# A change to a kernel

A Trainium2 kernel in raw Bass. Each change is traced through the code before it is run; then its result is given, and at the end why.

## The inputs

From the reference program:

~~~python
kernel_name = 'mk_gnn_preln_d4_gnn_r8_4cb9cf'
~~~

The reference program's inputs, by name, type and shape:

~~~text
x: float32 [1250, 512]
src: int32 [20000]
dst: int32 [20000]
edge_attr_8: float32 [20000, 8]
node_vec1: float32 [1250, 1]
L0_gnn_f_w1: float32 [64, 16]
L0_gnn_f_b1: float32 [16]
L0_gnn_f_w2: float32 [16, 16]
L0_gnn_f_b2: float32 [16]
L0_gnn_s1_w: float32 [4, 16, 512]
L0_gnn_s1_b: float32 [4, 512]
L0_gnn_b1_w: float32 [4, 16, 512]
L0_gnn_b1_b: float32 [4, 512]
L0_gnn_wq: float32 [4, 512, 512]
L0_gnn_bq: float32 [4, 512]
L0_gnn_wk: float32 [4, 512, 512]
L0_gnn_bk: float32 [4, 512]
L0_gnn_wv: float32 [4, 512, 512]
L0_gnn_bv: float32 [4, 512]
L0_gnn_wo: float32 [4, 512, 512]
L0_gnn_bo: float32 [4, 512]
L0_gnn_s2_w: float32 [4, 16, 512]
L0_gnn_s2_b: float32 [4, 512]
L0_gnn_b2_w: float32 [4, 16, 512]
L0_gnn_b2_b: float32 [4, 512]
L0_gnn_m_w1: float32 [4, 512, 512]
L0_gnn_m_b1: float32 [4, 512]
L0_gnn_m_w2: float32 [4, 512, 512]
L0_gnn_m_b2: float32 [4, 512]
L1_gnn_W1_0: float32 [512, 512]
L1_gnn_W1_1: float32 [512, 512]
L1_gnn_b1: float32 [512]
L1_gnn_gamma: float32 [512]
L1_gnn_beta: float32 [512]
L1_gnn_W2_0: float32 [512, 512]
L1_gnn_W2_1: float32 [512, 512]
L1_gnn_b2: float32 [512]
L2_gnn_Wq: float32 [512, 512]
L2_gnn_bq: float32 [512]
L2_gnn_Wk: float32 [512, 512]
L2_gnn_bk: float32 [512]
L2_gnn_Wv: float32 [512, 512]
L2_gnn_bv: float32 [512]
L2_gnn_Wo: float32 [512, 512]
L2_gnn_bo: float32 [512]
L2_gnn_ln_att_g: float32 [512]
L2_gnn_ln_att_b: float32 [512]
L2_gnn_ln_ff_g: float32 [512]
L2_gnn_ln_ff_b: float32 [512]
L2_gnn_W1: float32 [1024, 512]
L2_gnn_b1: float32 [1024]
L2_gnn_W2: float32 [512, 1024]
L2_gnn_b2: float32 [512]
L3_gnn_W1: float32 [512, 256]
L3_gnn_b1: float32 [256]
L3_gnn_W2: float32 [256, 512]
L3_gnn_b2: float32 [512]
~~~

## The kernel

This version passes the check below. Parts that the changes do not touch are left out, as marked.

~~~python
import numpy as np
import concourse.bass as bass
from concourse import mybir
# ... lines 4 to 9 stand in the diff
ACT = mybir.ActivationFunctionType
AX = mybir.AxisListType
N, D, E = 1250, 512, 20000
P, NT = 125, 10
KC = D // 128
EC = E // P
G = 8
NG = EC // G
BH = 8
LAYERS = 4
CHUNKS = [(0, 500), (500, 500), (1000, 250)]
# ... lines 21 to 24 left out
SK = 111
# ... lines 26 to 33 left out
class At:
    def __init__(self, base, per=0, layer=None):
        self.base, self.per, self.layer = base, per, layer
    def value(self, k):
        return self.base + k if self.layer is None else self.layer * self.per + (self.base + k)
def wait(eng, sem, at, k=0):
    if at.layer is not None:
        assert at.base + k > 0, "a loop's wait must be positive in its first turn"
    if at.base + k > 0:
        eng.wait_ge(sem, at.value(k))
def build(nc, A):
    ctx = ExitStack()
# ... lines 46 to 51 stand in the diff
            top[0] += words
            assert top[0] <= WORDS, top[0]
            return a
        def view(at, rows, *shape):
            ap = arena[0:rows, at:at + int(np.prod(shape))]
            if len(shape) == 2:
                ap = ap.rearrange("p (a b) -> p a b", a=shape[0])
            if len(shape) == 3:
                ap = ap.rearrange("p (a b c) -> p a b c", a=shape[0], b=shape[1])
            return ap
        aX, aV = region(NT * D), region(NT * D)
        aT1, aT2, aT3 = region(KC * N), region(KC * N), region(KC * N)
        aP, aPT, aLC = region(2 * N), region(2 * N), region(2 * N)
        aW = region(4 * KC * D)
        aR = region(BH * N)
        aO = region(D)
        SMALL = 1500
        X = view(aX, P, NT, D)
        V = view(aV, P, NT, D)
        T1 = view(aT1, 128, KC, N)
        T2 = view(aT2, 128, KC, N)
        T3 = view(aT3, 128, KC, N)
        H8 = view(aT2, 128, 2 * KC, N)
        DENSE = view(aT3, P, NT, N)
        LC = view(aLC, P, 2, N)
        PR = view(aP, P, 2, N)
        PT = view(aPT, P, 2, NT * P)
        W = view(aW, 128, 4, KC * D)
# ... lines 80 to 86 stand in the diff
        CWH, CWM = [view(r + k * D, SK, D).bitcast(BF16) for k in range(2)]; r += 2 * D
# ... lines 88 to 97 stand in the diff
            s[0] += int(np.prod(shape))
# ... lines 99 to 101 left out
        COLB, QBS = small(128, 12), small(128, 4)
# ... lines 103 to 107 left out
        BSEL = small(SK, 64).bitcast(BF16)[:, 0:P]
# ... lines 109 to 143 left out
        banks = ctx.enter_context(nc.psum_tensor("banks", [128, 8, 512], F32))
        def bank(b, rows=P, n=512):
            return banks[0:rows, b, 0:n]
# ... lines 147 to 163 left out
        names = """ends_in edges_in noise_in zero_ready cnt_zeroed neg_ready bia_cleared bia_cleared_late keyc_ready keyc_out keyb_in0 keyb_in1
            consts_ready gmax_ready gmax_all shift_ready exp_ready eq_ready eqd_ready grp_sum sums_out idx_ready
            counted lsum_ready lse_log lse_ready gathered mrg_diff mrg_exp mrg_log mrg_ready scattered
            lc_pre lc_log lc_ready phase_ready emb_ready emb_mm emb_act cond_mm cond_built cond_parts conds_clear
            conds_in cwr_in cws_ready
# ... lines 169 to 205 stand in the diff
        stage("dense", dense_in=16, dense_ready=NT)
        stage("prop1", grp_done=12, out_a=6, out_d=6)
# ... lines 208 to 221 stand in the diff
        stage("r3", w0_in=16, grp_done=NT, out_a=NT // 2, out_d=NT // 2)
        stage("ct", c_in0=8 * NT, c_in1=8 * NT, ct_done=NT, dense_ready=NT)
# ... lines 224 to 226 left out
        per = {n: sum(a.get(n, 0) for _, a in timeline[order.index("loop"):order.index("end")]) for n in names}
        def at(name, layer=None):
            k = order.index(name)
            inside = order.index("loop") < k < order.index("end")
            assert inside == (layer is not None), name
            def get(sem):
                base = sum(a.get(sem, 0) for _, a in timeline[:k])
                if inside:
                    return At(base, per[sem], layer)
                return At(base + (LAYERS - 1) * per[sem] * (k >= order.index("end")))
            return get
        def grp_free(eng, t, g, alternate=True):
            if g < 4:
                return
            if not alternate:
                wait(eng, S["out_a"], t("out_a"), g - 3)
            elif g % 2 == 0:
                wait(eng, S["out_a"], t("out_a"), (g - 4) // 2 + 1)
            else:
                wait(eng, S["out_d"], t("out_d"), (g - 4) // 2 + 1)
        @block.sync
        def _(sp):
            def load(dst, src, name):
                sp.dma_start(dst, src).then_inc(S[name], 16)
# ... lines 251 to 265 left out
            def loop_wait(name, at_, k=0):
                wait(sp, S[name], at_, k)
                sp.sem_inc(S["sp_passed"], 1)
# ... lines 269 to 282 left out
            for g in range(NG):
# ... lines 284 to 288 left out
                if g == 1:
# ... lines 290 to 292 left out
                    sp.wait_ge(S["neg_ready"], 1)
                if g >= 2:
# ... lines 295 to 323 stand in the diff
                    wait(sp, S["x_upd"], t("x_upd"), i - 1)
# ... lines 325 to 332 left out
            sp.wait_ge(S["dinv_ready"], 1)
            with nc.allow_non_contiguous_dma(reason="ten words of each partition, 5 KB in all"):
# ... lines 335 to 340 stand in the diff
                load(xs_rows[i], X[:, i, :], "x_saved")
            wait(sp, S["gb_used"], At(0), 1)
# ... lines 343 to 350 stand in the diff
            wait(sp, S["yT_out"], t("yT_out"))
            wait(sp, S["out_a"], t("out_a"))
            wait(sp, S["out_d"], t("out_d"))
            sp.wait_ge(S["scattered"], 16 * EC)
# ... lines 355 to 360 left out
            wait(sp, S["max_ready"], t("max_ready"), BH * NT)
            load(W[:, 3, :], A["w2"][3], "w3_in")
# ... lines 363 to 374 stand in the diff
            for i in range(NT):
                if i >= 2:
                    wait(sp, S["x_upd"], t("x_upd"), i - 1)
# ... lines 378 to 439 left out
        def _(v):
            mine = [0, None]
            def step(ins):
# ... lines 443 to 449 stand in the diff
                        o = v.bn_stats(BN[:, i, :], src[:, i, :])
# ... lines 451 to 463 left out
                for i in range(NT):
# ... lines 465 to 474 left out
                    else:
                        v.tensor_tensor(y, XN[:, i % 2, :], GB[:, 0, :], ALU.mult).then_inc(S["gate"], 1)
                        wait_gate()
                        if slope is None:
                            v.tensor_tensor(y, y, GB[:, 1, :], ALU.add).then_inc(S["y_ready"], 1)
                        else:
# ... lines 481 to 492 stand in the diff
                        o = v.tensor_tensor(dst[:, i, :], dst[:, i, :], bank(i % 4), ALU.add)
                    else:
                        o = v.tensor_copy(dst[:, i, :], bank(i % 4))
                    o.then_inc(S["x_upd"], 1)
# ... lines 497 to 502 stand in the diff
            def residual(t, stats=True):
                for i in range(NT):
                    wait(v, S[f"res_in{i % 2}"], t(f"res_in{i % 2}"), 16 * (i // 2 + 1))
                    v.tensor_tensor(X[:, i, :], X[:, i, :], Y[:, i % 2, :], ALU.add).then_inc(S["x_upd"], 1)
                    if i:
                        wait(v, S["x_upd"], t("x_upd"), i)
# ... lines 509 to 515 stand in the diff
                for j, (a, n) in enumerate(CHUNKS):
                    for which, dst in ((0, T2), (1, T3)):
                        for m in range(KC):
                            if g % 2:
                                wait(v, S["grp_done"], t("grp_done"), g + 1)
                                b = COLB[:, 4 * which + m:4 * which + m + 1]
                                if which == 0:
                                    o = v.tensor_scalar(dst[:, m, a:a + n], bank(g % 4, 128, n), b, scale, ALU.add, ALU.mult)
                                else:
# ... lines 525 to 543 stand in the diff
                    for m in range(chunks):
                        if g % 2:
                            wait(v, S["grp_done"], t("grp_done"), g + 1)
                            v.tensor_copy(dst[:, m, a:a + n], bank(g % 4, 128, n)).then_inc(S["out_d"], 1)
                        g += 1
# ... lines 549 to 557 left out
                v.scalar_tensor_tensor(dst, CWR, PARTM[:, 2:3], dst, ALU.mult, ALU.add).then_inc(S["cws_ready"], 1)
# ... lines 559 to 565 left out
                    v.tensor_scalar(c, c, float(2.0 ** -60), None, ALU.max).then_inc(S["lc_pre"], 1)
                else:
                    wait(v, S["lc_log"], t("lc_log"), i + 1)
                    v.scalar_tensor_tensor(c, c, 1.0e30, c, ALU.mult, ALU.min).then_inc(S["lc_ready"], 1)
# ... lines 570 to 579 left out
            def attention(t, heads, third):
# ... lines 581 to 604 left out
                def take_rows(i):
# ... lines 606 to 613 left out
                    v.tensor_tensor(OS.rearrange("p (h x) -> p h x", h=heads), bank(6 + i % 2).rearrange("p (h x) -> p h x", h=heads),
                                    rd.unsqueeze(2).to_broadcast([P, heads, D // heads]), ALU.mult).then_inc(S["o_ready"], 1)
                if not third:
# ... lines 617 to 623 stand in the diff
                        take_blocks(n - 1)
                    if n >= 2 and (n - 2) % heads == heads - 1:
                        take_rows((n - 2) // heads)
                    if not third and n < steps:
                        i, h = divmod(n, heads)
                        if 1 <= i < NT - 1 and h in (0, 2):
# ... lines 630 to 635 stand in the diff
            v.tensor_copy(DSTG, DSTJ)
            step(v.tensor_copy(KEYC, SRCJ))
            v.scalar_tensor_tensor(KEYC, KEYC, float(N), DSTG, ALU.mult, ALU.add).then_inc(S["keyc_ready"], 1)
# ... lines 639 to 733 left out
            step(v.scalar_tensor_tensor(tmp, tmp, BACK, attr, ALU.add, ALU.subtract))
# ... lines 735 to 740 stand in the diff
                t = at("n1", L)
                wait(v, S["xn_ready"], t("xn_ready"))
# ... lines 743 to 757 stand in the diff
            assert per_gates == GATES_PER_LAYER, per_gates
# ... lines 759 to 767 left out
            v.tensor_scalar(DINV, DEG, 1.0, None, ALU.max).then_inc(S["deg_clip"], 1)
            v.wait_ge(S["deg_sqrt"], 1)
            step(v.reciprocal(DINV, DINV))
            v.tensor_tensor(DINV, DINV, FLAG, ALU.mult).then_inc(S["dinv_ready"], 1)
# ... lines 772 to 775 left out
                v.scalar_tensor_tensor(DENSE[:, i, :], DENSE[:, i, :], DINV[:, i:i + 1], DINVB, ALU.mult, ALU.mult).then_inc(S["dense_ready"], 1)
            take_groups(at("prop1"), T2, KC)
            update(at("conv1"), V, add=False)
            norm(at("mid1"), V, "affine", dst=V, slope=0.01)
# ... lines 780 to 786 stand in the diff
                wait(v, S["xn_ready"], t("xn_ready"), i + 1 - NT)
# ... lines 788 to 799 stand in the diff
            residual(at("res2"))
# ... lines 801 to 804 left out
                v.tensor_scalar(V[:, g, 0:256], bank(g % 4, P, 256), 0.0, None, ALU.max).then_inc(S["out_d"], 1)
# ... lines 806 to 811 left out
                v.tensor_tensor(DENSE[:, i, i * P:(i + 1) * P], DENSE[:, i, i * P:(i + 1) * P], IDENT[0:P, 0:P], ALU.add).then_inc(S["dense_ready"], 1)
# ... lines 813 to 815 left out
            for i in range(NT):
                wait(v, S["upd_done"], t("upd_done"), i + 1)
                step(v.tensor_tensor(X[:, i, :], X[:, i, :], bank(i % 4), ALU.add))
                v.sem_inc(S["x_upd"], 1)
# ... lines 820 to 826 stand in the diff
                if kind == "relu":
# ... lines 828 to 837 left out
                for i in range(NT):
                    if i >= 2:
# ... lines 840 to 851 stand in the diff
                g = 0
                for j, (a, n) in enumerate(CHUNKS):
                    for which, dst in ((0, T2), (1, T3)):
                        for m in range(KC):
                            if g % 2 == 0:
                                wait(act, S["grp_done"], t("grp_done"), g + 1)
                                if which == 0:
                                    o = act.activation(dst[:, m, a:a + n], bank(g % 4, 128, n), ACT.Identity, bias=QBS[:, m:m + 1], scale=scale)
                                else:
                                    o = act.activation(dst[:, m, a:a + n], bank(g % 4, 128, n), ACT.Identity, bias=COLB[:, 4 + m:5 + m])
                                o.then_inc(S["out_a"], 1)
                            g += 1
                for i in range(NT):
                    if g % 2 == 0:
                        wait(act, S["grp_done"], t("grp_done"), g + 1)
                        act.activation(V[:, i, :], bank(g % 4), ACT.Copy).then_inc(S["out_a"], 1)
                    g += 1
            def take_groups(t, dst, chunks, func=ACT.Copy, cols=None, every=False):
                g = 0
                for j, (a, n) in enumerate(CHUNKS):
                    for m in range(chunks):
                        if g % 2 == 0 or every:
                            wait(act, S["grp_done"], t("grp_done"), g + 1)
                            if cols is None:
                                o = act.activation(dst[:, m, a:a + n], bank(g % 4, 128, n), func)
                            else:
# ... lines 878 to 883 stand in the diff
                    wait(act, S["lc_pre"], t("lc_pre"), i + 1)
                    act.activation(LC[:, i % 2, :], LC[:, i % 2, :], ACT.Ln).then_inc(S["lc_log"], 1)
# ... lines 886 to 893 left out
                for n in range(steps + 3):
# ... lines 895 to 900 left out
                    if n < steps:
# ... lines 902 to 905 left out
                        if heads == 4 and 1 <= i < NT - 1 and h == 1:
# ... lines 907 to 916 stand in the diff
            act.wait_ge(S["edges_in"], 16 * 3)
            act.activation(EX, ATTR, ACT.Exp, bias=SHIFT).then_inc(S["exp_ready"], 1)
            for j, (a, n) in enumerate(CHUNKS):
                act.wait_ge(S["emb_mm"], j + 1)
                act.activation(PHASE[0:CD, 1, a:a + n], bank(4 + j, CD, n), ACT.Silu, bias=FB[:, 0:1]).then_inc(S["emb_act"], 1)
# ... lines 922 to 945 stand in the diff
            norm(at("pre3"), X, "relu")
# ... lines 947 to 952 left out
        def _(pe):
# ... lines 954 to 980 left out
            def project(out, w, m, a, n, k=KC, width=D, src=T1):
                for c in range(k):
                    o = pe.matmul(out, w[:, c * width + m * 128:c * width + (m + 1) * 128], src[:, c, a:a + n], start=(c == 0), stop=(c == k - 1))
                return o
            def rows_of(out, i, parts, row, n=D):
                first = True
                for src, w, k in parts:
                    for c in range(k):
# ... lines 989 to 1011 stand in the diff
                per_chunk = 128 // dh
# ... lines 1013 to 1047 left out
                for n in range(steps + 2):
# ... lines 1049 to 1051 left out
                        turn_rows((n - 2) // heads)
                    if n < steps:
# ... lines 1054 to 1071 stand in the diff
                for j, (a, n) in enumerate(CHUNKS):
# ... lines 1073 to 1081 left out
            for g in range(NG):
# ... lines 1083 to 1092 left out
                if g == 0:
                    for j, (a, n) in enumerate(CHUNKS):
                        pe.wait_ge(S["emb_act"], j + 1)
                        pe.matmul(bank(4 + j, CD, n), FW2, PHASE[0:CD, 1, a:a + n], start=True, stop=True).then_inc(S["cond_mm"], 1)
            pe.wait_ge(S["sums_out"], NG)
            pe.wait_ge(S["conds_in"], 16 * (len(STACK) + 1))
# ... lines 1099 to 1119 stand in the diff
            wait(pe, S["x_upd"], t("x_upd"))
# ... lines 1121 to 1134 left out
            wait(pe, S["yT_out"], t("yT_out"))
            wait(pe, S["w2_in"], t("w2_in"), 16)
            wait(pe, S["w3_in"], t("w3_in"), 16)
# ... lines 1138 to 1144 stand in the diff
            wait(pe, S["cws_ready"], t("cws_ready"))
            wait(pe, S["oT_out"], t("oT_out"))
            wait(pe, S["t_out_d"], t("t_out_d"))
# ... lines 1148 to 1159 stand in the diff
            wait(pe, S["cws_ready"], t("cws_ready"))
            wait(pe, S["yT_out"], t("yT_out"))
# ... lines 1162 to 1188 left out
def kernel(**inputs):
# ... lines 1190 to 1194 left out
    def parts(w):
        *lead, k, m = w.shape
        w = w.reshape(*lead, k // 128, 128, m)
        return np.moveaxis(w, -3, -2).reshape(*lead, 128, k // 128 * m)
    def cols(b):
        return np.moveaxis(b.reshape(*b.shape[:-1], -1, 128), -1, -2)
    src, dst = f["src"].reshape(P, EC), f["dst"].reshape(P, EC)
    L0, L1, L2, L3 = (lambda n, k=k: f[f"L{k}_gnn_{n}"] for k in range(4))
    def stacked(weights=None, *biases):
# ... lines 1204 to 1207 left out
        row = np.concatenate(biases)
# ... lines 1209 to 1220 left out
    arr = {
        "x": f["x"],
        "src_pc": src, "dst_pc": dst,
        "src_cp": np.ascontiguousarray(src.T).reshape(P, EC), "dst_cp": np.ascontiguousarray(dst.T).reshape(P, EC),
# ... lines 1225 to 1231 stand in the diff
        "l1_gamma": L1("gamma").reshape(1, D), "l1_beta": L1("beta").reshape(1, D),
# ... lines 1233 to 1240 left out
    A = {k: nc.dram_tensor("in_" + k, a.shape, _mybir.dt.from_np(a.dtype), kind="ExternalInput").ap() for k, a in arr.items()}
    A["out"] = nc.dram_tensor("out", (N, D), _mybir.dt.float32, kind="ExternalOutput").ap()
# ... lines 1243 to 1245 left out
~~~

## The check

Each version is built for the chip and then run in the instruction-level simulator with its race detector on. The run must end, and the outputs must be finite and agree with the reference within bounds. A version can fail by a data race, a semaphore race, a deadlock, NaN or inf, wrong values, a read of memory that it has not written, or a refusal by the build. The simulator fills memory that was never written with NaN and refuses most reads of bytes that still belong to an earlier tile.

## Change 1, to the kernel above

~~~diff
--- before.py
+++ after.py
@@ -4,6 +4,7 @@
 from contextlib import ExitStack
 F32 = mybir.dt.float32
 BF16 = mybir.dt.bfloat16
+F32R = mybir.dt.float32r
 I32 = mybir.dt.int32
 U32 = mybir.dt.uint32
 ALU = mybir.AluOpType
@@ -46,6 +47,7 @@
     with ctx:
         WORDS = 53200
         arena = ctx.enter_context(nc.sbuf_tensor("arena", [128, WORDS], F32))
+        arena_start = nc.sbuf_base - 4 * WORDS
         top = [0]
         def region(words):
             a = top[0]
@@ -80,7 +82,7 @@
         BIA = [view(aLC, P, N, BH), view(aR, P, N, BH)]
         CR = view(aW + 2 * KC * D, P, 2, N)
         OS = view(aO, P, D)
-        r = aR
+        r = aR + 904
         CONDS = view(r, SK, N // 2).bitcast(BF16)
         DINVB = view(r, P, N); r += N // 2
         CWR = view(r, SK, 2 * D); r += 2 * D
@@ -88,10 +90,25 @@
         CWS = [view(r + k * D, SK, D).bitcast(BF16) for k in range(2)]; r += 2 * D
         XN = view(r, P, 2, D); r += 2 * D
         Y = view(r, P, 2, D); r += 2 * D
-        ATTR = view(r, P, EC * BH); r += EC * BH
-        GB = view(r, P, 2, D); r += 2 * D
+        ATTR = view(r, P, EC * BH)
+        GB = view(r, P, 2, D); r += EC * BH
         NEG = view(r, P, 625); r += 625
         assert r <= aR + BH * N
+        def part(name, at_, words):
+            first = at_ // 8 * 8
+            t = nc.alloc_sbuf_tensor_at(name, [128, at_ - first + words], F32R, offset=arena_start + 4 * first)
+            return t[:, at_ - first:at_ - first + words]
+        def by_chunk(ap):
+            return ap.rearrange("p (c n) -> p c n", c=KC)
+        T1P = [by_chunk(part("T1_high", aT1, KC * N)), by_chunk(part("T1_low", aW + 2 * KC * D, KC * N))]
+        T2P = [[part(f"T2_{which}_{c}", a + c * N, N) for c in range(KC)] for which, a in (("high", aT2), ("low", aT3))]
+        class Weight:
+            def __init__(self, name, raw, high):
+                self.raw = view(raw, 128, KC * D)
+                self.high, self.low = part(name + "_high", high, KC * D), part(name + "_low", raw, KC * D)
+        WQ, WK, WV = [Weight(n, a, a + KC * D) for n, a in (("WQ", aV), ("WK", aW), ("WV", aP))]
+        WO, WU, WD = WK, WQ, WV
+        WU2 = [Weight(f"WU{k}", aP + k * KC * D, aV + k * KC * D) for k in range(2)]
         s = [region(SMALL)]
         def small(rows, *shape):
             v = view(s[0], rows, *shape)
@@ -169,37 +186,37 @@
             x_in res_in0 res_in1 stats_ready std_ready rstd_ready xn_ready cond_ready y_ready yT_ready yT_out
             w0_in w1_in w2_in w3_in col_in gb_in gb_used qbs_ready grp_done out_a out_d upd_done x_upd
             lct_in0 lct_in1 bia_in0 bia_in1 s_done max_ready negmax p_ready t_done t_out_a t_out_d pv_done o_ready oT_done oT_out
-            deg_clip deg_sqrt dinv_ready dinv_out dinv_in dense_in dense_ready x_saved c_in0 c_in1 ct_done
+            deg_clip deg_sqrt dinv_ready dinv_out dinv_in dense_in dense_ready x_saved w4_in w5_in yT_hi oT_hi hi_ready w_ready c_in0 c_in1 ct_done
             final_ready final_out v_step gate sp_passed""".split()
         S = {n: ctx.enter_context(nc.semaphore(n)) for n in names}
         block = ctx.enter_context(nc.Block())
         timeline = []
         def stage(name, **adds):
             timeline.append((name, adds))
-        def norm_stage(name, kind, transposed=True, **more):
+        def norm_stage(name, kind, transposed=True, in_parts=False, **more):
             adds = dict(stats_ready=1, std_ready=1, rstd_ready=1, xn_ready=NT, **more)
             if kind != "relu":
                 adds.update(y_ready=NT)
             if kind == "cond":
                 adds.update(cond_ready=NT)
             if transposed:
-                adds.update(yT_ready=NT, yT_out=NT)
+                adds.update(yT_ready=NT, yT_out=NT, yT_hi=NT * in_parts)
             stage(name, **adds)
         def att_stage(name, heads, **more):
             n = heads * NT
             stage(name, s_done=n, max_ready=n, negmax=n, p_ready=n, t_done=n, t_out_a=n, t_out_d=n, pv_done=n,
                   o_ready=NT, oT_done=NT, oT_out=NT, **more)
-        stage("start", x_in=16 * NT, cws_ready=1)
+        stage("start", x_in=16 * NT, cws_ready=1, w0_in=16, w1_in=16, hi_ready=2, w_ready=2)
         norm_stage("pre0", "relu", transposed=False)
         stage("loop")
-        norm_stage("n1", "cond")
-        stage("qkv", w0_in=16, w1_in=16, w2_in=16, col_in=16, cws_ready=1, qbs_ready=1, grp_done=34, out_a=17, out_d=17)
-        att_stage("att", 4, lct_in0=8 * NT, lct_in1=8 * NT, lc_pre=NT, lc_log=NT, lc_ready=NT, gathered=16 * EC // LAYERS,
+        norm_stage("n1", "cond", in_parts=True)
+        stage("qkv", w2_in=16, hi_ready=1, w_ready=1, col_in=16, cws_ready=1, qbs_ready=1, grp_done=34, out_a=17, out_d=17)
+        att_stage("att", 4, w3_in=16, hi_ready=1, w_ready=1, oT_hi=NT, lct_in0=8 * NT, lct_in1=8 * NT, lc_pre=NT, lc_log=NT, lc_ready=NT, gathered=16 * EC // LAYERS,
                   mrg_diff=NG // LAYERS, mrg_exp=NG // LAYERS, mrg_log=NG // LAYERS, mrg_ready=NG // LAYERS)
-        stage("wo", w3_in=16, upd_done=NT, x_upd=NT)
-        norm_stage("n2", "cond")
-        stage("up", w0_in=16, cws_ready=1, grp_done=12, out_a=6, out_d=6)
-        stage("down", w1_in=16, upd_done=NT, x_upd=NT)
+        stage("wo", w4_in=16, w5_in=16, hi_ready=2, w_ready=2, upd_done=NT, x_upd=NT)
+        norm_stage("n2", "cond", in_parts=True)
+        stage("up", w1_in=16, hi_ready=1, w_ready=1, cws_ready=1, grp_done=12, out_a=12, out_d=12)
+        stage("down", w0_in=16, hi_ready=1, w_ready=1, upd_done=NT, x_upd=NT)
         stage("end")
         stage("res1", res_in0=8 * NT, res_in1=8 * NT, x_upd=NT)
         norm_stage("pre1", "relu")
@@ -208,14 +225,14 @@
         stage("conv1", w0_in=16, w1_in=16, upd_done=NT, x_upd=NT)
         norm_stage("mid1", "affine", gb_in=32)
         stage("prop2", grp_done=12, out_a=6, out_d=6)
-        stage("conv2", w2_in=16, w3_in=16, upd_done=NT, x_upd=NT)
+        stage("conv2", w0_in=16, w1_in=16, w2_in=16, w4_in=16, w3_in=16, hi_ready=3, w_ready=3, upd_done=NT, x_upd=NT)
         norm_stage("pre2", "relu", transposed=False)
-        norm_stage("z1", "affine", gb_in=32, cws_ready=1)
-        stage("qkv2", w0_in=16, w1_in=16, w2_in=16, col_in=16, qbs_ready=1, grp_done=34, out_a=17, out_d=17)
+        norm_stage("z1", "affine", in_parts=True, gb_in=32, cws_ready=1)
+        stage("qkv2", col_in=16, qbs_ready=1, grp_done=34, out_a=17, out_d=17)
         att_stage("att2", BH, cws_ready=1, bia_in0=8 * NT, bia_in1=8 * NT)
-        stage("wo2", w3_in=16, upd_done=NT, x_upd=NT)
-        norm_stage("z2", "affine", gb_in=32, cws_ready=1)
-        stage("up2", w0_in=16, col_in=16, grp_done=24, out_a=24)
+        stage("wo2", w3_in=16, w0_in=16, hi_ready=2, w_ready=2, upd_done=NT, x_upd=NT)
+        norm_stage("z2", "affine", in_parts=True, gb_in=32, cws_ready=1)
+        stage("up2", col_in=16, grp_done=24, out_a=24)
         stage("down2", w2_in=16, upd_done=NT, x_upd=NT)
         stage("res2", res_in0=8 * NT, res_in1=8 * NT, x_upd=NT)
         norm_stage("pre3", "relu")
@@ -295,29 +312,36 @@
                     clear_biases(sp, CLEAR_STEP * (g - 2), CLEAR_STEP, "bia_cleared")
             sp.wait_ge(S["cnt_zeroed"], 16 * (NT + 1))
             sp.wait_ge(S["conds_in"], 16 * (len(STACK) + 1))
+            load(WK.raw, A["w0"][0, 1], "w1_in")
+            sp.wait_ge(S["lse_ready"], 1)
+            load(WQ.raw, A["w0"][0, 0], "w0_in")
             with sp.Fori(0, LAYERS) as L:
                 w0 = A["w0"][bass.ds(L, 1), :, :, :].rearrange("o m p x -> (o m) p x")
-                for k in range(3):
-                    load(W[:, k, :], w0[k], f"w{k}_in")
+                w0_next = A["w0"][bass.ds(L + 1, 1), :, :, :].rearrange("o m p x -> (o m) p x")
+                load(WV.raw, w0[2], "w2_in")
                 load(COLB, A["colb"][bass.ds(L, 1), :, :].rearrange("o p x -> (o p) x"), "col_in")
-                load(W[:, 3, :], w0[3], "w3_in")
                 loop_wait("cws_ready", at("n1", L)("cws_ready"))
                 load(CWR, A["cw"][bass.ds(L, 1), 1, :, :].rearrange("o p x -> (o p) x"), "cwr_in")
                 t = at("att", L)
                 sp.wait_ge(S["counted"], 16 * EC)
-                sp.wait_ge(S["lse_ready"], 1)
                 for i in range(NT):
                     if i >= 2:
                         loop_wait("max_ready", t("max_ready"), 4 * (i - 1))
                     load(LC[:, i % 2, :], cnt_rows[i], f"lct_in{i % 2}")
                     if i == 1:
                         loop_wait("grp_done", t("grp_done"))
-                        load(W[:, 0, :], w0[4], "w0_in")
-                        load(W[:, 1, :], w0[5], "w1_in")
+                        load(WO.raw, w0[3], "w3_in")
                         loop_wait("cws_ready", t("cws_ready"))
                         load(CWR, A["cw"][bass.ds(L + 1, 1), 0, :, :].rearrange("o p x -> (o p) x"), "cwr_in")
-                t = at("down", L)
-                loop_wait("x_upd", t("x_upd"), NT)
+                t = at("wo", L)
+                loop_wait("pv_done", t("pv_done"))
+                load(WU.raw, w0[4], "w4_in")
+                load(WD.raw, w0[5], "w5_in")
+                loop_wait("upd_done", t("upd_done"), NT)
+                load(WK.raw, w0_next[1], "w1_in")
+                loop_wait("grp_done", at("down", L)("grp_done"))
+                load(WQ.raw, w0_next[0], "w0_in")
+                loop_wait("x_upd", at("down", L)("x_upd"), NT)
             t = at("res1")
             for i in range(NT):
                 if i >= 2:
@@ -335,6 +359,10 @@
                 load(dinv_dram[:, :].rearrange("t p -> p t"), DINV, "dinv_out")
             sp.wait_ge(S["dinv_out"], 16)
             load(DINVB, dinv_dram[:, :].rearrange("(o t) p -> o (t p)", o=1).to_broadcast([P, N]), "dinv_in")
+            wait(sp, S["grp_done"], at("conv2")("grp_done"))
+            load(WK.raw, A["w2"][1], "w1_in")
+            load(WQ.raw, A["w2"][0], "w0_in")
+            load(WV.raw, A["w2"][2], "w4_in")
             t = at("pre2")
             wait(sp, S["x_upd"], t("x_upd"))
             for i in range(NT):
@@ -343,8 +371,6 @@
             load(CWR, A["later_rows"][0], "cwr_in")
             for k in range(2):
                 load(GB[:, k, :], A["l2_lnb"][k:k + 1, :].to_broadcast([P, D]), "gb_in")
-            for k in range(3):
-                load(W[:, k, :], A["w2"][k], f"w{k}_in")
             load(COLB[:, 0:8], A["l2_colb"], "col_in")
             t = at("att2")
             wait(sp, S["grp_done"], t("grp_done"))
@@ -363,12 +389,11 @@
             for k in range(2):
                 load(GB[:, k, :], A["l2_lnb"][2 + k:3 + k, :].to_broadcast([P, D]), "gb_in")
             load(COLB[:, 0:8], A["l2_b1"], "col_in")
-            load(W[:, 0:2, :].rearrange("p a b -> p (a b)"), A["l2_w1"], "w0_in")
+            wait(sp, S["pv_done"], t("pv_done"), BH * NT)
+            load(view(aP, 128, 2 * KC * D), A["l2_w1"], "w0_in")
+            load(W[:, 0:2, :].rearrange("p a b -> p (a b)"), A["l2_w2"], "w2_in")
             wait(sp, S["cws_ready"], at("wo2")("cws_ready"))
             load(CWR, A["later_rows"][2], "cwr_in")
-            t = at("z2")
-            wait(sp, S["upd_done"], t("upd_done"))
-            load(W[:, 2:4, :].rearrange("p a b -> p (a b)"), A["l2_w2"], "w2_in")
             t = at("res2")
             wait(sp, S["x_upd"], t("x_upd"))
             sp.wait_ge(S["x_saved"], 16 * NT)
@@ -443,7 +468,15 @@
                 mine[0] += 1
                 ins.then_inc(S["v_step"], 1)
                 v.wait_ge(S["v_step"], mine[0] if mine[1] is None else mine[1] * V_LOOP_STEPS + mine[0])
-            def norm(t, src, kind, dst=None, slope=None, source=None):
+            def low_T(t, i, name="yT"):
+                wait(v, S[name + "_hi"], t(name + "_hi"), i + 1)
+                cols = slice(i * P, (i + 1) * P)
+                b = banks[0:128, (4 if name == "yT" else 6) + i % 2, 0:500].rearrange("p (c x) -> p c x", c=KC)
+                v.tensor_tensor(T1P[1][:, :, cols], b, T1P[0][:, :, cols].bitcast(F32), ALU.subtract).then_inc(S[name + "_out"], 1)
+            def low_part(w, t, k):
+                wait(v, S["hi_ready"], t("hi_ready"), k + 1)
+                v.tensor_tensor(w.low, w.raw, w.high.bitcast(F32), ALU.subtract).then_inc(S["w_ready"], 1)
+            def norm(t, src, kind, dst=None, slope=None, source=None, in_parts=False):
                 if source is not None:
                     v.wait_ge(S["x_in"], 16 * NT)
                     for i in range(NT):
@@ -481,12 +514,17 @@
                             v.tensor_tensor(y, y, GB[:, 1, :], ALU.add).then_inc(S["gate"], 1)
                             wait_gate()
                             v.scalar_tensor_tensor(y, y, slope, y, ALU.mult, ALU.max).then_inc(S["y_ready"], 1)
+                    if in_parts and i >= 2:
+                        low_T(t, i - 2)
+                if in_parts:
+                    low_T(t, NT - 2)
+                    low_T(t, NT - 1)
             gates = [0]
             GATES_PER_LAYER = 2 * NT
             def wait_gate():
                 gates[0] += 1
                 v.wait_ge(S["gate"], gates[0] if mine[1] is None else mine[1] * GATES_PER_LAYER + gates[0])
-            def update(t, dst, add=True, stats=True):
+            def update(t, dst, add=True, stats=True, split_after={}):
                 for i in range(NT):
                     wait(v, S["upd_done"], t("upd_done"), i + 1)
                     if add:
@@ -497,6 +535,8 @@
                     if stats and i:
                         wait(v, S["x_upd"], t("x_upd"), i)
                         v.bn_stats(BN[:, i - 1, :], dst[:, i - 1, :])
+                    if i in split_after:
+                        low_part(split_after[i], t, list(split_after).index(i))
                 if stats:
                     wait(v, S["x_upd"], t("x_upd"), NT)
                     step(v.bn_stats(BN[:, NT - 1, :], dst[:, NT - 1, :]))
@@ -509,7 +549,7 @@
                         v.bn_stats(BN[:, i - 1, :], X[:, i - 1, :])
                 wait(v, S["x_upd"], t("x_upd"), NT)
                 step(v.bn_stats(BN[:, NT - 1, :], X[:, NT - 1, :]))
-            def qkv(t, scale):
+            def qkv(t, scale, values=None):
                 wait(v, S["col_in"], t("col_in"), 16)
                 v.tensor_scalar(QBS, COLB[:, 0:4], scale, None, ALU.mult).then_inc(S["qbs_ready"], 1)
                 g = 0
@@ -525,19 +565,22 @@
                                     o = v.tensor_scalar(dst[:, m, a:a + n], bank(g % 4, 128, n), b, None, ALU.add)
                                 o.then_inc(S["out_d"], 1)
                             g += 1
+                    if j == 0 and values is not None:
+                        low_part(values, t, 0)
                 for i in range(NT):
                     if g % 2:
                         wait(v, S["grp_done"], t("grp_done"), g + 1)
                         v.tensor_copy(V[:, i, :], bank(g % 4)).then_inc(S["out_d"], 1)
                     g += 1
-            def up(t, cols):
+            def up(t, next_keys):
                 g = 0
                 for j, (a, n) in enumerate(CHUNKS):
                     for m in range(KC):
-                        if g % 2:
-                            wait(v, S["grp_done"], t("grp_done"), g + 1)
-                            v.tensor_scalar(T2[:, m, a:a + n], bank(g % 4, 128, n), cols[:, m:m + 1], 0.0, ALU.add, ALU.max).then_inc(S["out_d"], 1)
+                        wait(v, S["out_a"], t("out_a"), g + 1)
+                        v.tensor_tensor(T2P[1][m][:, a:a + n], T3[:, m, a:a + n], T2P[0][m][:, a:a + n].bitcast(F32), ALU.subtract).then_inc(S["out_d"], 1)
                         g += 1
+                    if j == 0:
+                        low_part(next_keys, t, 0)
             def take_groups(t, dst, chunks):
                 g = 0
                 for j, (a, n) in enumerate(CHUNKS):
@@ -617,7 +660,7 @@
                     for part in range(2):
                         for i in range(2):
                             log_counts(t, i, part)
-                for n in range(steps + 2):
+                for n in range(steps + (2 if third else 4)):
                     if n < steps:
                         scores_max(n)
                     if 1 <= n <= steps:
@@ -630,6 +673,10 @@
                             log_counts(t, i + 1, h // 2)
                         if n % 8 in (3, 6):
                             merge(t, n // 8, n % 8 // 4)
+                        if n == 13:
+                            low_part(WO, t, 0)
+                    if not third and n >= 4 and (n - 4) % heads == heads - 1:
+                        low_T(t, (n - 4) // heads, "oT")
             v.memset(ZERO, 0.0).then_inc(S["zero_ready"], 1)
             v.memset(EPSC, EPS)
             v.wait_ge(S["ends_in"], 16 * 2)
@@ -735,6 +782,8 @@
             step(v.tensor_scalar(CNT, NGRP, 1.5, None, ALU.is_ge))
             step(v.tensor_tensor(tmp, tmp, CNT.unsqueeze(2).to_broadcast([P, EC, BH]), ALU.mult))
             v.tensor_tensor(attr, attr, tmp, ALU.add).then_inc(S["lse_ready"], 1)
+            low_part(WK, at("start"), 0)
+            low_part(WQ, at("start"), 1)
             start_steps, start_gates = mine[0], gates[0]
             with v.Fori(0, LAYERS) as L:
                 mine[1] = L
@@ -743,15 +792,15 @@
                 for i in range(NT):
                     o = v.bn_stats(BN[:, i, :], X[:, i, :])
                 step(o)
-                norm(t, X, "cond")
-                qkv(at("qkv", L), 128.0 ** -0.5)
+                norm(t, X, "cond", in_parts=True)
+                qkv(at("qkv", L), 128.0 ** -0.5, values=WV)
                 split(CWS[1], cwr("qkv", L))
                 attention(at("att", L), 4, False)
-                update(at("wo", L), X)
-                norm(at("n2", L), X, "cond")
-                up(at("up", L), COLB[:, 8:12])
+                update(at("wo", L), X, split_after={4: WU, 6: WD})
+                norm(at("n2", L), X, "cond", in_parts=True)
+                up(at("up", L), WK)
                 split(CWS[0], cwr("up", L))
-                update(at("down", L), X, stats=False)
+                update(at("down", L), X, stats=False, split_after={5: WQ})
                 wait(v, S["x_upd"], at("down", L)("x_upd"), NT)
                 per_steps, per_gates = mine[0] - start_steps, gates[0] - start_gates
             assert per_steps == V_LOOP_STEPS, per_steps
@@ -780,7 +829,7 @@
             wait(v, S["y_ready"], at("mid1")("y_ready"), NT)
             v.sem_inc(S["gb_used"], 1)
             take_groups(at("prop2"), T2, KC)
-            update(at("conv2"), X)
+            update(at("conv2"), X, split_after={2: WK, 4: WQ, 6: WV})
             norm(at("pre2"), X, "relu")
             t = at("z1")
             for i in range(NT):
@@ -788,12 +837,12 @@
                 o = v.bn_stats(BN[:, i, :], X[:, i, :])
             step(o)
             split(CWS[1], cwr("z1"))
-            norm(t, X, "affine")
+            norm(t, X, "affine", in_parts=True)
             qkv(at("qkv2"), 0.125)
             attention(at("att2"), BH, True)
             split(CWS[0], cwr("att2"))
-            update(at("wo2"), X)
-            norm(at("z2"), X, "affine")
+            update(at("wo2"), X, split_after={5: WU2[0], 7: WU2[1]})
+            norm(at("z2"), X, "affine", in_parts=True)
             split(CWS[1], cwr("z2"))
             update(at("down2"), X, stats=False)
             wait(v, S["x_upd"], at("down2")("x_upd"), NT)
@@ -820,7 +869,10 @@
                 v.scalar_tensor_tensor(X[:, i, :], GB[:, 0, :], DEG1[:, i:i + 1], X[:, i, :], ALU.mult, ALU.add).then_inc(S["final_ready"], 1)
         @block.scalar
         def _(act):
-            def norm(t, src, kind, dst=None, transposed=True):
+            def high_part(w, name, t, k):
+                wait(act, S[name], t(name), k)
+                act.activation(w.high, w.raw, ACT.Copy).then_inc(S["hi_ready"], 1)
+            def norm(t, src, kind, dst=None, transposed=True, in_parts=False):
                 wait(act, S["stats_ready"], t("stats_ready"), 1)
                 act.activation(STD, VARC, ACT.Sqrt).then_inc(S["std_ready"], 1)
                 wait(act, S["rstd_ready"], t("rstd_ready"), 1)
@@ -840,12 +892,13 @@
                         wait(act, S["y_ready"], t("y_ready"), i - 1)
                     act.activation(XN[:, i % 2, :], src[:, i, :], ACT.Identity, bias=NMR[:, i:i + 1], scale=RSTD[:, i:i + 1]).then_inc(S["xn_ready"], 1)
                     if i >= 2:
-                        take_T(t, i - 2)
-                take_T(t, NT - 2)
-                take_T(t, NT - 1)
-            def take_T(t, i):
+                        take_T(t, i - 2, in_parts)
+                take_T(t, NT - 2, in_parts)
+                take_T(t, NT - 1, in_parts)
+            def take_T(t, i, in_parts=False):
                 wait(act, S["yT_ready"], t("yT_ready"), i + 1)
-                act.activation(T1[:, :, i * P:(i + 1) * P], banks[0:128, 4 + i % 2, 0:500].rearrange("p (c x) -> p c x", c=KC), ACT.Copy).then_inc(S["yT_out"], 1)
+                dst, done = (T1P[0], "yT_hi") if in_parts else (T1, "yT_out")
+                act.activation(dst[:, :, i * P:(i + 1) * P], banks[0:128, 4 + i % 2, 0:500].rearrange("p (c x) -> p c x", c=KC), ACT.Copy).then_inc(S[done], 1)
             def qkv(t, scale):
                 wait(act, S["col_in"], t("col_in"), 16)
                 wait(act, S["qbs_ready"], t("qbs_ready"), 1)
@@ -878,6 +931,16 @@
                                 o = act.activation(dst[:, m, a:a + n], bank(g % 4, 128, n), func, bias=cols[:, m:m + 1])
                             o.then_inc(S["out_a"], 1)
                         g += 1
+            def hidden(t, cols):
+                g = 0
+                for j, (a, n) in enumerate(CHUNKS):
+                    for m in range(KC):
+                        wait(act, S["grp_done"], t("grp_done"), g + 1)
+                        act.activation(T3[:, m, a:a + n], bank(g % 4, 128, n), ACT.Relu, bias=cols[:, m:m + 1])
+                        act.activation(T2P[0][m][:, a:a + n], bank(g % 4, 128, n), ACT.Relu, bias=cols[:, m:m + 1]).then_inc(S["out_a"], 1)
+                        g += 1
+                    if j == 0:
+                        high_part(WK, "w1_in", t, 16)
             def attention(t, heads):
                 steps = heads * NT
                 def log_counts(i):
@@ -907,10 +970,13 @@
                             log_counts(i + 1)
                         if heads == 4 and n % 8 == 5:
                             merge(n // 8)
+                        if heads == 4 and n == 12:
+                            high_part(WO, "w3_in", t, 16)
                     if n >= 3 and (n - 3) % heads == heads - 1:
                         i = (n - 3) // heads
                         wait(act, S["oT_done"], t("oT_done"), i + 1)
-                        act.activation(T1[:, :, i * P:(i + 1) * P], banks[0:128, 6 + i % 2, 0:500].rearrange("p (c x) -> p c x", c=KC), ACT.Copy).then_inc(S["oT_out"], 1)
+                        dst, done = (T1P[0], "oT_hi") if heads == 4 else (T1, "oT_out")
+                        act.activation(dst[:, :, i * P:(i + 1) * P], banks[0:128, 6 + i % 2, 0:500].rearrange("p (c x) -> p c x", c=KC), ACT.Copy).then_inc(S[done], 1)
             act.wait_ge(S["phase_ready"], 1)
             act.activation(PHASE[:, 0, :], PHASE[:, 0, :], ACT.Sin).then_inc(S["emb_ready"], 1)
             act.wait_ge(S["shift_ready"], 1)
@@ -922,24 +988,37 @@
             norm(at("pre0"), X, "relu", dst=X, transposed=False)
             act.wait_ge(S["lsum_ready"], 1)
             act.activation(TMP, TMP, ACT.Ln).then_inc(S["lse_log"], 1)
+            t = at("start")
+            high_part(WK, "w1_in", t, 16)
+            high_part(WQ, "w0_in", t, 16)
             with act.Fori(0, LAYERS) as L:
-                norm(at("n1", L), X, "cond")
+                norm(at("n1", L), X, "cond", in_parts=True)
+                high_part(WV, "w2_in", at("qkv", L), 16)
                 qkv(at("qkv", L), 128.0 ** -0.5)
                 attention(at("att", L), 4)
-                norm(at("n2", L), X, "cond")
-                take_groups(at("up", L), T2, KC, ACT.Relu, COLB[:, 8:12])
+                high_part(WU, "w4_in", at("wo", L), 16)
+                high_part(WD, "w5_in", at("wo", L), 16)
+                norm(at("n2", L), X, "cond", in_parts=True)
+                hidden(at("up", L), COLB[:, 8:12])
+                high_part(WQ, "w0_in", at("down", L), 16)
             norm(at("pre1"), X, "relu", dst=V)
             act.wait_ge(S["deg_clip"], 1)
             act.activation(DINV, DINV, ACT.Sqrt).then_inc(S["deg_sqrt"], 1)
             take_groups(at("prop1"), T2, KC)
             norm(at("mid1"), V, "affine")
             take_groups(at("prop2"), T2, KC)
+            t = at("conv2")
+            high_part(WK, "w1_in", t, 16)
+            high_part(WQ, "w0_in", t, 16)
+            high_part(WV, "w4_in", t, 16)
             act.wait_ge(S["x_saved"], 16 * NT)
             norm(at("pre2"), X, "relu", dst=X, transposed=False)
-            norm(at("z1"), X, "affine")
+            norm(at("z1"), X, "affine", in_parts=True)
             qkv(at("qkv2"), 0.125)
             attention(at("att2"), BH)
-            norm(at("z2"), X, "affine")
+            for w in WU2:
+                high_part(w, "w0_in", at("wo2"), 16)
+            norm(at("z2"), X, "affine", in_parts=True)
             t = at("up2")
             wait(act, S["col_in"], t("col_in"), 16)
             take_groups(t, H8, 2 * KC, ACT.Silu, COLB[:, 0:8], every=True)
@@ -989,23 +1068,39 @@
                         pe.matmul(out, src[:, c, i * P:(i + 1) * P], w[:, c * n:(c + 1) * n], start=first, stop=False)
                         first = False
                 return pe.matmul(out, BSEL, row, start=False, stop=True)
+            def project_parts(out, weights, m, a, n, width=D):
+                for c in range(KC):
+                    w, at_ = (weights[0], c) if len(weights) == 1 else (weights[c // 2], c % 2)
+                    cols = slice(at_ * width + m * 128, at_ * width + (m + 1) * 128)
+                    pe.matmul(out, w.high[:, cols], T1P[0][:, c, a:a + n], start=(c == 0), stop=False)
+                    pe.matmul(out, w.high[:, cols], T1P[1][:, c, a:a + n], start=False, stop=False)
+                    o = pe.matmul(out, w.low[:, cols], T1P[0][:, c, a:a + n], start=False, stop=(c == KC - 1))
+                return o
+            def rows_of_parts(out, i, src, w, row):
+                for c in range(KC):
+                    high, low = [x[c][:, i * P:(i + 1) * P] if isinstance(x, list) else x[:, c, i * P:(i + 1) * P] for x in src]
+                    cols = slice(c * D, (c + 1) * D)
+                    pe.matmul(out, high, w.high[:, cols], start=(c == 0), stop=False)
+                    pe.matmul(out, high, w.low[:, cols], start=False, stop=False)
+                    pe.matmul(out, low, w.high[:, cols], start=False, stop=False)
+                return pe.matmul(out, BSEL, row, start=False, stop=True)
             def T1_chunk(t, name, j):
                 a, n = CHUNKS[j]
                 wait(pe, S["yT_out"], t("yT_out"), (a + n) // P - NT)
-            def qkv(t, row):
+            def qkv(t, row, values):
+                wait(pe, S["w_ready"], t("w_ready"))
                 g = 0
                 for j, (a, n) in enumerate(CHUNKS):
                     T1_chunk(t, "yT_out", j)
-                    for which in (0, 1):
-                        wait(pe, S[f"w{which}_in"], t(f"w{which}_in"), 16)
+                    for w in (WQ, WK):
                         for m in range(KC):
                             grp_free(pe, t, g)
-                            project(bank(g % 4, 128, n), W[:, which, :], m, a, n).then_inc(S["grp_done"], 1)
+                            project_parts(bank(g % 4, 128, n), [w], m, a, n).then_inc(S["grp_done"], 1)
                             g += 1
-                wait(pe, S["w2_in"], t("w2_in"), 16)
+                wait(pe, S["w_ready"], values)
                 for i in range(NT):
                     grp_free(pe, t, g)
-                    rows_of(bank(g % 4), i, [(T1, W[:, 2, :], KC)], row).then_inc(S["grp_done"], 1)
+                    rows_of_parts(bank(g % 4), i, T1P, WV, row).then_inc(S["grp_done"], 1)
                     g += 1
             def attention(t, heads):
                 dh, steps = D // heads, heads * NT
@@ -1054,18 +1149,23 @@
                         turn(n)
                     if 1 <= n <= steps:
                         product(n - 1)
+            def update_parts(t, src, w, row):
+                for i in range(NT):
+                    if i >= 4:
+                        wait(pe, S["x_upd"], t("x_upd"), i - 3)
+                    rows_of_parts(bank(i % 4), i, src, w, row).then_inc(S["upd_done"], 1)
             def update(t, parts, row):
                 for i in range(NT):
                     if i >= 4:
                         wait(pe, S["x_upd"], t("x_upd"), i - 3)
                     rows_of(bank(i % 4), i, parts, row).then_inc(S["upd_done"], 1)
-            def groups(t, w, chunks, k=KC, width=D, alternate=True):
+            def groups(t, w, chunks, width=D):
                 g = 0
                 for j, (a, n) in enumerate(CHUNKS):
                     T1_chunk(t, "yT_out", j)
                     for m in range(chunks):
-                        grp_free(pe, t, g, alternate)
-                        project(bank(g % 4, 128, n), w, m, a, n, width=width).then_inc(S["grp_done"], 1)
+                        grp_free(pe, t, g, alternate=False)
+                        project_parts(bank(g % 4, 128, n), w, m, a, n, width=width).then_inc(S["grp_done"], 1)
                         g += 1
             def propagate(t, chunks):
                 g = 0
@@ -1099,21 +1199,22 @@
             pe.wait_ge(S["consts_ready"], 2)
             with pe.Fori(0, LAYERS) as L:
                 cond_norm(at("n1", L), CWS[0])
-                qkv(at("qkv", L), CWS[0][:, 0:D])
+                t = at("qkv", L)
+                w = t("w_ready")
+                qkv(t, CWS[0][:, 0:D], At(w.base + 1, w.per, L))
                 attention(at("att", L), 4)
                 t = at("wo", L)
-                wait(pe, S["w3_in"], t("w3_in"), 16)
+                wait(pe, S["w_ready"], t("w_ready"))
                 wait(pe, S["oT_out"], t("oT_out"))
                 wait(pe, S["t_out_d"], t("t_out_d"))
-                update(t, [(T1, W[:, 3, :], KC)], CWS[0][:, D:2 * D])
+                update_parts(t, T1P, WO, CWS[0][:, D:2 * D])
                 cond_norm(at("n2", L), CWS[1])
-                wait(pe, S["w0_in"], at("up", L)("w0_in"), 16)
-                groups(at("up", L), W[:, 0, :], KC)
+                wait(pe, S["w_ready"], at("up", L)("w_ready"))
+                groups(at("up", L), [WU], KC)
                 t = at("down", L)
-                wait(pe, S["w1_in"], t("w1_in"), 16)
                 wait(pe, S["out_a"], t("out_a"))
                 wait(pe, S["out_d"], t("out_d"))
-                update(t, [(T2, W[:, 1, :], KC)], CWS[1][:, 0:D])
+                update_parts(t, T2P, WD, CWS[1][:, 0:D])
             transposes(at("pre1"), V, "xn_ready")
             t = at("prop1")
             wait(pe, S["dense_ready"], t("dense_ready"))
@@ -1138,7 +1239,7 @@
             update(t, [(T1, W[:, 2, :], KC), (T2, W[:, 3, :], KC)], CWS[0][:, D:2 * D])
             transposes(at("z1"), None, "y_ready")
             wait(pe, S["cws_ready"], at("qkv2")("cws_ready"))
-            qkv(at("qkv2"), CWS[1][:, 0:D])
+            qkv(at("qkv2"), CWS[1][:, 0:D], at("qkv2")("w_ready"))
             attention(at("att2"), BH)
             t = at("wo2")
             wait(pe, S["w3_in"], t("w3_in"), 16)
@@ -1148,12 +1249,12 @@
             update(t, [(T1, W[:, 3, :], KC)], CWS[0][:, 0:D])
             transposes(at("z2"), None, "y_ready")
             t = at("up2")
-            wait(pe, S["w0_in"], t("w0_in"), 16)
-            groups(t, W[:, 0:2, :].rearrange("p a b -> p (a b)"), 2 * KC, width=2 * D, alternate=False)
+            wait(pe, S["w_ready"], t("w_ready"))
+            groups(t, WU2, 2 * KC, width=2 * D)
             t = at("down2")
             wait(pe, S["w2_in"], t("w2_in"), 16)
             wait(pe, S["out_a"], t("out_a"))
-            update(t, [(H8, W[:, 2:4, :].rearrange("p a b -> p (a b)"), 2 * KC)], CWS[0][:, D:2 * D])
+            update(t, [(H8, W[:, 0:2, :].rearrange("p a b -> p (a b)"), 2 * KC)], CWS[0][:, D:2 * D])
             transposes(at("pre3"), None, "xn_ready")
             t = at("r3")
             wait(pe, S["w0_in"], t("w0_in"), 16)
@@ -1225,7 +1326,7 @@
         "edge_attr": f["edge_attr_8"].reshape(P, EC * BH),
         "noise": f["node_vec1"].reshape(1, N),
         "f_w1": L0("f_w1"), "f_w2": L0("f_w2"), "f_b": np.stack([L0("f_b1"), L0("f_b2")], 1),
-        "w0": np.stack([parts(L0(n)) for n in ("wq", "wk", "wv", "wo", "m_w1", "m_w2")], 1),
+        "w0": np.concatenate([np.stack([parts(L0(n)) for n in ("wq", "wk", "wv", "wo", "m_w1", "m_w2")], 1), np.zeros((1, 6, 128, KC * D), np.float32)]),
         "colb": np.concatenate([cols(L0(n)) for n in ("bq", "bk", "m_b1")], 2),
         "cw": cw, "later_rows": later, "part_mask": part_mask,
         "w1": np.stack([parts(L1(n)) for n in ("W1_0", "W1_1", "W2_0", "W2_1")]),
~~~

### Trace

1. The diff in order.
- Header: `F32R` and `arena_start` are added.
- Layout: `r = aR + 904`; `GB` starts at `ATTR`'s address; `part`, `T1P`, `T2P`, `Weight` and `WU2` are added.
- Semaphores: `w4_in w5_in yT_hi oT_hi hi_ready w_ready` are added and the stage counts are redone.
- SP: weights go to `WQ/WK/WV`, with prefetch of the next layer.
- Vector: `low_T`, `low_part`, `up`, `split_after`.
- Scalar: `high_part`, `hidden`, `take_T` into the high part.
- PE: three products per chunk, with `w_ready` waits.
- Host: `w0` gains a zero fifth layer.

2. Addresses in words: aX 0, aV 5120, aT1 10240, aT2 15240, aT3 20240, aP 25240, aPT 27740, aLC 30240, aW 32740, aR 40932, aO 50932, small 51444 to 52944. No region is added. WQ is 5120 to 9216, inside V. WK is 32740 to 36836. T1_low is 36836 to 41836, exactly aR+904. WV is 25240 to 29336, below aLC. From aR+904, r adds 625+5*1024+1280+625 and ends at aR+8554. This is under 10000, so the builder's assertion holds.

3. Does `part` name the right bytes? `first` rounds down to 8 words and the slice adds the remainder back, so T1_low begins at word 36836. The base follows from `nc.sbuf_base` just after the arena allocation. Both names then denote the same physical bytes.

4. Is each weight ready in the loop? `w_ready` has base 2 at `qkv` and per-layer sum 1+1+2+1+1=6. PE waits 2+6L for WQ and WK, 3+6L for WV, 4+6L for WO, and 6+6L for WU and WD. WK's increment to 7 comes in `up` and WQ's to 8 in `down`, so the next turn's 2+6 is met. `hi_ready` has the same counts, and Scalar produces in the order Vector consumes. The last trip prefetches layer 4, which the zero block supplies.

5. Are weight slots overwritten early? WV/WD raw at aP is loaded at loop start after `x_upd` NT of `down`, so WD's products are done. PR is written only after scores, which follow the value products on PE. WO overwrites WK after `loop_wait("grp_done", t("grp_done"))` for all 34 groups. WU overwrites V and WD overwrites PR/PT after all 40 `pv_done`. WK is reloaded after `upd_done` NT, and WQ after the `up` groups. In `qkv`, V's first write waits group 25, past all 24 projections from WQ and WK. These accesses are ordered.

6. Can the two-stage transpose output deadlock? In `norm`, Vector does `low_T(t, i - 2)` after y_i, and Scalar has done `take_T` for i-2 in its own turn i. For i=2 tile 0 needs only `yT_hi` 1; the last turns handle 8 and 9. In attention, row i is turned by PE at n=4i+5, copied by Scalar at 4i+6 and reduced by Vector at 4i+7. The product that reuses bank 6+i%2 for row i+2 starts at PE turn 4i+9. For row 9, Vector needs n=43, which `steps + 4` gives. No cycle shows in the printed lines.

7. Is the hidden layer safe? Scalar writes T3 and the high part, then signals `out_a`. Vector waits g+1 and writes low over T3 in place. PE reuses the bank after `out_a` g-3 and starts `down` after both bases. `out_a` and `out_d` are 12 each, as staged. Scalar reads of PSUM and its F32R writes go to SBUF, which the engine may write.

8. The later layers. Loads into WK, WQ and WV wait for the prop2 groups, when conv1 has finished with W0/W1 and V has been propagated. conv2's W2/W3 overlap T1_low, but z1 writes that only after conv2's rows. BIA[0] covers aW from the start of att2, after the qkv2 groups. Then l2_w1 and l2_w2 are loaded after 80 `pv_done`. WU2 high lies in V after the same wait. The chunk map `weights[c // 2]` with width 1024 matches the two halves of l2_w1.

9. Does `GB` over `ATTR` stay apart? The old code placed them 1280 words apart; now `GB = view(r, P, 2, D)` shares ATTR's first 1024 words. Before the loop Vector runs `v.tensor_tensor(attr, attr, tmp, ALU.add)`, and 20 merge groups run across the four layers. Edge values for the biases are then scattered, counted by `scattered` up to `16 * EC`. The scatter's source operand is in the left-out part, but ATTR holds per-edge, per-head values that it might send.

10. When does GB land? `mid1` carries `gb_in=32` and its normalization reads GB, so SP fills GB in the left-out lines before `sp.wait_ge(S["dinv_ready"], 1)`. The only visible wait for scatters on SP is `sp.wait_ge(S["scattered"], 16 * EC)`, after the z1 work and ahead of att2. That is two stages later. The last merges are Vector work inside layer 3, so `x_upd` orders the merges before GB, but not all the scatter DMA reads. Those are 160 transfers issued elsewhere. The Trainium skill's DMA page says that DMAs are not ordered with one another without the completion semaphore. If the scatters read ATTR, a wait hidden before the GB load would be needed, and the old separate layout gave no reason for one there.

11. Other legality. The matmul mixes F32R products and a bf16 bias product in one fp32 bank; the Trainium skill does not forbid it. Each chain starts once with `c == 0` and ends on the bias row. `low_part` is elementwise in place with identical order, and both its inputs lie in SBUF on the same start partition.

12. Weighing: semaphore totals, slots and the transpose pipeline close. The open place is GB's load over ATTR while scatters may still read it, with the only visible `scattered` wait coming later. This would be an unordered DMA write against DMA reads, reported before wrong values are compared. The exact source of the scatter is left out, so the forecast is a race with moderate confidence.

Verdict before the run: it fails with a data race (chance of passing: 48 in 100).

### Result

The version passed the check.

## Why change 1 passed

A near version failed with a semaphore race:

~~~text
SemaphoreRace: SP (I-348) increments semaphore 159:w2_in from 80 to 96 and is not ordered after PE (I-11457)'s wait for it >= 80, which can be met by SP (I-339) (incremented it to 80) and also by this update: on hardware the wait may pass after either.
~~~

From that version to this one:

~~~diff
--- before.py
+++ after.py
@@ -226,5 +226,5 @@
         norm_stage("mid1", "affine", gb_in=32)
         stage("prop2", grp_done=12, out_a=6, out_d=6)
-        stage("conv2", w0_in=16, w1_in=16, w2_in=32, w3_in=16, hi_ready=3, w_ready=3, upd_done=NT, x_upd=NT)
+        stage("conv2", w0_in=16, w1_in=16, w2_in=16, w4_in=16, w3_in=16, hi_ready=3, w_ready=3, upd_done=NT, x_upd=NT)
         norm_stage("pre2", "relu", transposed=False)
         norm_stage("z1", "affine", in_parts=True, gb_in=32, cws_ready=1)
@@ -363,5 +363,5 @@
             load(WK.raw, A["w2"][1], "w1_in")
             load(WQ.raw, A["w2"][0], "w0_in")
-            load(WV.raw, A["w2"][2], "w2_in")
+            load(WV.raw, A["w2"][2], "w4_in")
             t = at("pre2")
             wait(sp, S["x_upd"], t("x_upd"))
@@ -1011,5 +1011,5 @@
             high_part(WK, "w1_in", t, 16)
             high_part(WQ, "w0_in", t, 16)
-            high_part(WV, "w2_in", t, 32)
+            high_part(WV, "w4_in", t, 16)
             act.wait_ge(S["x_saved"], 16 * NT)
             norm(at("pre2"), X, "relu", dst=X, transposed=False)
~~~

The easiest place to break is the prefetch of layer 2's weights during conv2. SP issues it after `wait(sp, S["grp_done"], at("conv2")("grp_done"))`, which proves that prop2's groups ended. PE comes to `wait(pe, S["w2_in"], t("w2_in"), 16)` only afterwards, so nothing orders that wait before SP's load.

Four layers leave `w2_in` at 64 and conv2's own weight brings it to 80. The near version also put `WV.raw` on `w2_in`, with `w2_in=32` in the stage. That is the message's I-348, from 80 to 96, ordered neither after PE's wait for >= 80 nor after I-339's increment, which that wait counts. The message states the rule: a wait must not be one that a further increment, ordered after neither the wait nor the increments it counts, can also meet. The Trainium skill's DMA page gives the mechanism: two DMAs in flight on one semaphore can fill each other's count.

Here `load(WV.raw, A["w2"][2], "w4_in")` takes `w4_in` from 64 to 80. Its printed conv2 consumer is `high_part(WV, "w4_in", t, 16)`, and `w2_in` stays at 80 until the load for `down2`. `w0_in` and `w1_in` are reused too, but conv1 staged those weights, and its products precede the prop2 groups that SP waits for. The run shows no fault in the simulator; a chip is not run.

The trace in hindsight. Step 8 went wrong by omission. It says "Loads into WK, WQ and WV wait for the prop2 groups" and tests only memory. It never asks which semaphore each load raises or whether an earlier wait on it is still pending. The printed `w4_in=16` in conv2, beside PE's wait on `w2_in`, would have shown the one delicate choice and closed it. Step 4 likewise counts `w_ready` and `hi_ready` but no load semaphore.

Step 10 chose the verdict. "The only visible wait for scatters on SP" was treated as the only wait, although neither the scatter's source nor `mid1`'s `GB` load is printed. Its "two stages later" is also a miscount: `att2` is six stages after `mid1`. "The old separate layout gave no reason for one there" was an assumption. The passing version does not have that second fault in the simulator. Step 11 says that each chain "ends on the bias row"; that holds for `rows_of_parts`, but a `project_parts` chain ends on its last `w.low` product and has no bias row. The addresses and the `w_ready` counts recount correctly.

To carry over. When a prefetch is moved earlier and raises a semaphore that another engine still waits on for an earlier load, check that this wait, or else the increments that it counts, are ordered before the new DMA's increment; correct totals and free memory do not establish it.
